# A change to a kernel

A Trainium2 kernel in raw Bass. Each change is traced through the code before it is run; then its result is given, and at the end why.

## The inputs

From the reference program:

~~~python
kernel_name = 'mk_vit_tower_d1_tok_img768_r4_075182'
~~~

The reference program's inputs, by name, type and shape:

~~~text
x: float32 [16, 3, 112, 112]
L0_tok_W_lin: float32 [192, 768]
L0_tok_b_lin: float32 [192]
L0_attn_Wqkv: float32 [576, 192]
L0_attn_Wp: float32 [192, 192]
L0_attn_bp: float32 [192]
L0_attn_w_q: float32 [12, 16]
L0_attn_w_k: float32 [12, 16]
L0_ffn_w_router: float32 [192, 8]
L0_ffn_wi: float32 [8, 192, 768]
L0_ffn_wo: float32 [8, 768, 192]
~~~

## The kernel

This version passes the check below. Parts that the changes do not touch are left out, as marked.

~~~python
from contextlib import ExitStack
import numpy as np
import concourse.bass as bass
from concourse import mybir
F32 = mybir.dt.float32
F32R = mybir.dt.float32r
BF16 = mybir.dt.bfloat16
ALU = mybir.AluOpType
ACT = mybir.ActivationFunctionType
AX = mybir.AxisListType
IMAGES, N_TOK, D = 16, 49, 192
PATCH = 768
KT = PATCH // 128
HEADS, HD = 12, 16
SCALE = float(HD) ** -0.5
EPS = 1e-5
E, F, CAP = 8, 768, 30
G, S = 8, 98
GH = G // 2
TH = GH * S
DA, DB = 128, 64
FT = F // 128
HS = GH * CAP
SLOTS = G * CAP
EC = E * CAP
NB = 12
BANK_COLS = NB // 2 * N_TOK
A_COLS = 8 * N_TOK
B_COLS = 4 * N_TOK
QKV_J = DA + DB + DB + DB
QKV_W = D + 3 * QKV_J
SMALL = {}
# ... lines 33 to 49 left out
SMALL_W = sum(w for _, w in SMALL.values())
WI_B = F
WO = F + F // 2
WEXP = WO + FT * D
WI_W = WO
def build(nc, x_in, wtok_in, wqkv_in, small_in, wexp_in, out):
    ctx = ExitStack()
    with ctx:
        def sb(name, shape, dt=F32, scope=ctx):
            return scope.enter_context(nc.sbuf_tensor(name, shape, dt))
        def sem(name):
            return ctx.enter_context(nc.semaphore(name))
        ps = ctx.enter_context(nc.psum_tensor("ps", [128, 8, 512], F32))
        small = sb("small", [128, SMALL_W])
        def const(name, rows=128):
            at, w = SMALL[name]
            return small[0:rows, at:at + w]
# ... lines 67 to 77 left out
        x_hi = sb("x_hi", [S, G, D + DB], F32R)
        x_lo = sb("x_lo", [S, G, D + DB], F32R)
# ... lines 80 to 86 left out
        slot = sb("slot", [S, 2, GH * E])
        gate = sb("gate", [S, 2, 3, GH * E])
        cols = sb("cols", [S, 2, 6, GH])
        disp = sb("disp", [S, G, EC], F32R)
        comb = sb("comb", [S, G, EC])
        comb7 = sb("comb7", [S, G, HS])
        ei = {(c, p): sb(f"ei_{c}_{p}", [128, E, SLOTS], F32R) for c in "ab" for p in ("hi", "lo")}
        raw = sb("raw", [128, 2, WEXP])
        w = [sb(f"wexp{i}", [128, 2, WEXP], F32R) for i in range(2)]
        early = ExitStack()
        wqkv = sb("wqkv", [128, 2, QKV_W], F32, early)
        xnt_a = sb("xnt_a", [128, G * S], F32, early)
        xnt_b = sb("xnt_b", [DB + 1, G * S], F32, early)
        acol = sb("acol", [128, 2, 2, 5, NB], F32, early)
        def attention_tensors(half):
# ... lines 102 to 112 left out
        y_all = sb("y_all", [HS, 2, G, D])
# ... lines 114 to 125 left out
        added = sem("added")
# ... lines 127 to 132 left out
        xnt_ready = sem("xnt_ready")
        proj_ready = {j: sem(f"{j}_ready") for j in "qkv"}
        proj_held = {j: sem(f"{j}_held") for j in "qkv"}
        att_logits = [sem(f"att_logits{a}") for a in (1, 2)]
        att_max = [sem(f"att_max{a}") for a in (1, 2)]
        att_shift = [sem(f"att_shift{a}") for a in (1, 2)]
# ... lines 139 to 148 left out
        xn2t_ready = sem("xn2t_ready")
# ... lines 150 to 164 left out
        ei_psum = sem("ei_psum")
        ei_hi_ready = sem("ei_hi_ready")
        ei_lo_ready = sem("ei_lo_ready")
        combT_psum = sem("combT_psum")
        combT_ready = sem("combT_ready")
# ... lines 170 to 172 left out
        comb7T_ready = sem("comb7T_ready")
# ... lines 174 to 186 left out
        y_moved = [sem(f"y_moved{i}") for i in range(2)]
# ... lines 188 to 191 left out
        def blocks(bank):
            return ps[:, bank:bank + 2, 0:BANK_COLS].rearrange("p b (s n) -> p b s n", n=N_TOK)
        def halves(t):
            return t.rearrange("p (b s) n -> p b s n", b=2)
        def spread(col):
            return col.rearrange("p (b s) -> p b s", b=2).unsqueeze(3).broadcast_to([128, 2, NB // 2, N_TOK])
        EMBED_BANK = 0
        TURN_BANK = 2
        PROJ_BANK = {"q": (4, 4), "k": (6, 6), "v": (4, 4)}
        LOGIT_BANK = ((2, 2), (6, 6))
        OUT_BANK = (0, 4)
        DISP_BANK = (6, 0)
        COMBT_BANK = (2, 4)
        COMB7T_BANK = 6
        @block.sync
        def _(sp):
            half_k = KT // 2
            wtok_v = wtok_in.rearrange("p (k d) -> p k d", k=KT)
            x_v = x_in.rearrange("c p (k t) -> c p k t", k=KT)
            for k in (0, half_k):
                sp.dma_start(wtok[:, k:k + half_k, :], wtok_v[:, k:k + half_k, :]).then_inc(wtok_loaded[k // half_k], 16)
                sp.dma_start(x[:, 0, k:k + half_k], x_v[0, :, k:k + half_k]).then_inc(x_loaded[k // half_k], 16)
            sp.dma_start(small[:], small_in).then_inc(small_loaded, 16)
            sp.dma_start(x[:, 1], x_v[1]).then_inc(x_loaded[2], 16)
            sp.dma_start(wqkv[:].rearrange("p k d -> p (k d)"), wqkv_in).then_inc(wqkv_loaded, 16)
            sp.dma_start(x[:, 2], x_v[2]).then_inc(x_loaded[3], 16)
            sp.dma_start(x[:, 3], x_v[3]).then_inc(x_loaded[4], 16)
            def load_expert(e, ring):
                sp.dma_start(raw[:, ring, 0:WI_W], wexp_in[e, :, 0:WI_W]).then_inc(wi_loaded[ring], 16)
                sp.dma_start(raw[:, ring, WO:WEXP], wexp_in[e, :, WO:WEXP]).then_inc(wo_loaded[ring], 16)
            def move_y(e):
                sp.wait_ge(y_held, e + 1)
                for half in range(2):
                    dst = y_all[CAP * (e % 4):CAP * (e % 4) + CAP, e // 4, GH * half:GH * half + GH, :]
                    for g in range(GH):
                        sp.dma_start(dst[:, g, :], y[g * CAP:g * CAP + CAP, e % 2, half, :]).then_inc(y_moved[e % 2], 16)
            for e in range(2):
                load_expert(e, e)
            for e in range(2, E):
                sp.wait_ge(wi_hi, e - 1)
                sp.wait_ge(wi_lo, e - 1)
                sp.dma_start(raw[:, e % 2, 0:WI_W], wexp_in[e, :, 0:WI_W]).then_inc(wi_loaded[e % 2], 16)
                sp.wait_ge(wo_hi, e - 1)
                sp.wait_ge(wo_lo, e - 1)
                sp.dma_start(raw[:, e % 2, WO:WEXP], wexp_in[e, :, WO:WEXP]).then_inc(wo_loaded[e % 2], 16)
                if e >= 3:
                    move_y(e - 3)
            for e in range(E - 3, E - 1):
                move_y(e)
            for g in range(G):
                sp.wait_ge(res_ready, g + 1)
                sp.dma_start(out[g * S:(g + 1) * S, :], res[:, g, :]).then_inc(stored, 16)
            sp.wait_ge(stored, 16 * G)
        @block.tensor
        def _(pe):
            def mm(o, a, b, first, last):
                return nc.tensor.matmul(o, a, b, start=first, stop=last)
            def mm3(o, a, b, first, last):
                mm(o, a[0], b[0], first, False)
                mm(o, a[0], b[1], False, False)
                return mm(o, a[1], b[0], False, last)
            def embed(g):
                if g > 0 and g % 2 == 0:
                    pe.wait_ge(x_loaded[g // 2 + 1], 16)
                if g >= 2:
                    pe.wait_ge(added, g - 1)
                for k in range(KT):
                    if g == 0 and k % (KT // 2) == 0:
                        pe.wait_ge(wtok_loaded[k // (KT // 2)], 16)
                        pe.wait_ge(x_loaded[k // (KT // 2)], 16)
                    last = mm(ps[0:S, EMBED_BANK + g % 2, 0:D], x[:, g // 2, k, (g % 2) * S:(g % 2) * S + S],
                              wtok[:, k, :], k == 0, k == KT - 1)
                last.then_inc(tok_ready, 1)
            def transposed(g, done):
                b = TURN_BANK + g % 2
                nc.tensor.transpose(ps[0:DA, b, 0:S], xn[:, g, 0:DA], const("ident", S)[:, 0:S])
                nc.tensor.transpose(ps[0:DB, b, 128:128 + S], xn[:, g, DA:D], const("ident", S)[:, 0:S]).then_inc(done, 1)
            def turn(g):
                pe.wait_ge(xn_ready, g + 1)
                if g in (4, 5):
                    pe.wait_ge(att_shift[0], 1)
                elif g >= 2:
                    pe.wait_ge(xnt_ready, g - 1)
                transposed(g, tr_ready)
            def project(j, half):
                bank = PROJ_BANK[j][half]
                pe.wait_ge(xnt_ready, GH * (half + 1))
                if (j, half) == ("q", 0):
                    pe.wait_ge(wqkv_loaded, 16)
                elif (j, half) == ("q", 1):
                    pe.wait_ge(proj_held["v"], 1)
                elif (j, half) == ("k", 1):
                    pe.wait_ge(att_shift[1], 1)
                elif j == "v":
                    pe.wait_ge(proj_held["q"], half + 1)
                w0 = D + QKV_J * "qkv".index(j)
                t0 = TH * half
                w_a = [wqkv[0:(DA, DB)[k], k, w0:w0 + 128] for k in range(2)]
                w_b_low = [wqkv[0:(DA, DB)[k], k, w0 + 192:w0 + 320] for k in range(2)]
                w_b_high = [wqkv[0:(DA, DB)[k], k, w0 + 128:w0 + 256] for k in range(2)]
                xk = (xnt_a, xnt_b[0:DB])
                for k in range(2):
                    mm(ps[:, bank, 0:BANK_COLS], w_a[k], xk[k][:, t0:t0 + BANK_COLS], k == 0, k == 1)
                for k in range(2):
                    mm(ps[:, bank + 1, 0:A_COLS - BANK_COLS], w_a[k], xk[k][:, t0 + BANK_COLS:t0 + A_COLS], k == 0, k == 1)
                o = ps[:, bank + 1, A_COLS - BANK_COLS:BANK_COLS]
                for k in range(2):
                    mm(o, w_b_low[k], xk[k][:, t0:t0 + B_COLS], k == 0, False)
                    last = mm(o, w_b_high[k], xk[k][:, t0 + B_COLS:t0 + 2 * B_COLS], False, k == 1)
                last.then_inc(proj_ready[j], 1)
            def logits(stage, half):
                bank = LOGIT_BANK[stage][half]
                if stage == 0:
                    pe.wait_ge(blk_ready, 4)
                    pe.wait_ge(xnt_ready, GH * (half + 1))
                    pe.wait_ge(proj_held["q"], half + 1)
                    src = att[half]["q"]
                else:
                    pe.wait_ge(proj_held["k"], half + 1)
                    pe.wait_ge(kq_ready, half + 1)
                    src = att[half]["w"]
                src = src[:].rearrange("p s n -> p (s n)")
                mm(ps[:, bank, 0:BANK_COLS], blk[:, 2 * stage, :], src[:, 0:BANK_COLS], True, True)
                mm(ps[:, bank + 1, 0:A_COLS - BANK_COLS], blk[:, 2 * stage, :], src[:, BANK_COLS:A_COLS], True, True)
                mm(ps[:, bank + 1, A_COLS - BANK_COLS:BANK_COLS], blk[:, 2 * stage + 1, :], src[:, A_COLS:], True,
                   True).then_inc(att_logits[stage], 1)
            def acc(o, a, b, first, last):
                return nc.tensor.matmul(o, a, b, start=first, stop=last, skip_group_check=True)
            def residual_q(half):
                bank = OUT_BANK[half]
                pe.wait_ge(ones_row, 1)
                if half == 0:
                    pe.wait_ge(added, G)
                else:
                    pe.wait_ge(proj_held["v"], 2)
                for g in range(GH):
                    o = ps[0:S, bank + g // 2, g % 2 * D:g % 2 * D + D]
                    t = (GH * half + g) * S
                    acc(o, xnt_a[:, t:t + S], wqkv[:, 0, 0:D], g % 2 == 0, False)
                    acc(o, xnt_b[:, t:t + S], wqkv[0:DB + 1, 1, 0:D], False, False)
            def attention_out(half):
                bank = OUT_BANK[half]
                pe.wait_ge(u_ready, half + 1)
                u = att[half]["w"][:].rearrange("p s n -> p (s n)")
                for g in range(GH):
                    o = ps[0:S, bank + g // 2, g % 2 * D:g % 2 * D + D]
                    acc(o, u[:, g * S:g * S + S], const("wp_a"), False, False)
                    r, c = DB * (g // 2), A_COLS + g % 2 * S
                    last = acc(o, u[r:r + DB, c:c + S], const("wp_b")[r:r + DB, :], False, g % 2 == 1)
                    if g % 2 == 1:
                        last.then_inc(attn_out, 1)
            def turn2(g):
                pe.wait_ge(xn_ready, G + g + 1)
                if g < 2:
                    pe.wait_ge(att_shift[0], 2)
                else:
                    pe.wait_ge(xn2t_ready, g - 1)
                transposed(g, tr2_ready)
            def router(half):
                bank = OUT_BANK[half]
                for g in range(GH):
                    gg = GH * half + g
                    pe.wait_ge(xn2t_ready, gg + 1)
                    o = ps[0:S, bank, g * E:g * E + E]
                    mm(o, xn2t_a[:, gg, :], const("router_a"), True, False)
                    last = mm(o, xn2t_b[:, gg, :], const("router_b", DB), False, True)
                last.then_inc(router_ready, 1)
            def cumulate(half):
                bank = OUT_BANK[half] + 1
                pe.wait_ge(first_ready, half + 1)
                mm(ps[0:S, bank, 0:GH * E], tri[:], chosen[:, half, 0, :], True, True)
                mm(ps[0:S, bank, GH * E:2 * GH * E], ones[:], chosen[:, half, 0, :], True, False)
                pe.wait_ge(choice_ready, half + 1)
                mm(ps[0:S, bank, GH * E:2 * GH * E], tri[:], chosen[:, half, 1, :], False, True).then_inc(cum_ready, 1)
            def dispatch(g):
                pe.wait_ge(x_lo_ready, g // 2 + 1)
                pe.wait_ge(disp_ready, g // 2 + 1)
                bank = DISP_BANK[g % 2]
                if g == 0:
                    pe.wait_ge(att_shift[1], 2)
                elif g == 1:
                    pe.wait_ge(cum_used, 1)
                else:
                    pe.wait_ge(ei_lo_ready, 2 * (g - 1))
                for c in range(2):
                    for part in (x_hi, x_lo):
                        last = mm(ps[:, bank + c, 0:EC], part[:, g, c * 128:c * 128 + 128], disp[:, g, :], part is x_hi, part is x_lo)
                    last.then_inc(ei_psum, 1)
            def turn_comb(half):
                pe.wait_ge(comb_ready, half + 1)
                if half == 0:
                    pe.wait_ge(xn2t_ready, G)
                else:
                    pe.wait_ge(cum_used, 2)
                for q in range(4):
                    g = GH * half + q
                    b = COMBT_BANK[half] + q // 2
                    for s in range(2):
                        c = (q % 2 * 2 + s) * 128
                        rows = (HS, HS - CAP)[s]
                        last = nc.tensor.transpose(ps[0:rows, b, c:c + S], comb[:, g, s * HS:s * HS + rows],
                                                   const("ident", S)[:, 0:S])
                last.then_inc(combT_psum, 1)
            def turn_comb7():
                pe.wait_ge(comb7_ready, 2)
                pe.wait_ge(ei_lo_ready, 2 * G)
                for g in range(G):
                    last = nc.tensor.transpose(ps[0:HS, COMB7T_BANK + g // GH, g % GH * 128:g % GH * 128 + S],
                                               comb7[:, g, :], const("ident", S)[:, 0:S])
                last.then_inc(comb7T_psum, 1)
            def expert_in(e, buf):
                pe.wait_ge(wi_hi, e + 1)
                pe.wait_ge(wi_lo, e + 1)
                def from_a(f, o, first):
                    return mm3(o, [w[buf][:, p, f * 128:f * 128 + 128] for p in range(2)],
                               [ei["a", p][:, e, :] for p in ("hi", "lo")], first, not first)
                def from_b(f, o, first):
                    r, c = DB * (f // 3), WI_B + f % 3 * 128
                    return mm3(o, [w[buf][r:r + DB, p, c:c + 128] for p in range(2)],
                               [ei["b", p][r:r + DB, e, :] for p in ("hi", "lo")], first, not first)
                for pair in range(FT // 2):
                    o = [ps[:, 3 * buf + pair, t * SLOTS:t * SLOTS + SLOTS] for t in range(2)]
                    if pair == 1:
                        from_b(2, o[0], True).then_inc(lower_rows, 1)
                        from_a(2, o[0], False)
                        from_a(3, o[1], True)
                        pe.wait_ge(lower_rows, e + 1)
                        last = from_b(3, o[1], False)
                    else:
                        for t in range(2):
                            from_a(2 * pair + t, o[t], True)
                            last = from_b(2 * pair + t, o[t], False)
                    last.then_inc(hid_psum, 1)
# ... lines 425 to 437 left out
            def mixed(g):
                return ps[0:S, g // 2, g % 2 * 256:g % 2 * 256 + D]
# ... lines 440 to 447 left out
            project("k", 0)
            logits(0, 0)
            project("v", 0)
            embed(4)
            embed(5)
            logits(1, 0)
            embed(6)
            turn(4)
            embed(7)
            for g in range(5, 8):
                turn(g)
            residual_q(0)
            project("q", 1)
            project("k", 1)
            logits(0, 1)
            attention_out(0)
            project("v", 1)
            logits(1, 1)
            residual_q(1)
            for g in range(4):
                turn2(g)
            router(0)
            pe.wait_ge(cast_ready, 2)
            cumulate(0)
            attention_out(1)
            for g in range(4):
                dispatch(g)
            for g in range(4, 8):
                turn2(g)
            router(1)
            turn_comb(0)
            cumulate(1)
            for g in range(4, 8):
                dispatch(g)
            turn_comb(1)
            pe.wait_ge(combT_ready, 1)
            pe.wait_ge(ei_hi_ready, 2 * G)
            pe.wait_ge(ei_lo_ready, 2 * G)
            expert_in(0, 0)
            turn_comb7()
            for e in range(E - 1):
                if e == 0:
                    pe.wait_ge(combT_ready, 2)
                else:
                    pe.wait_ge(hid_lo, 3 * e)
                expert_in(e + 1, (e + 1) % 2)
                if e == 0:
                    pe.wait_ge(comb7T_ready, 1)
                else:
                    pe.wait_ge(y_held, e)
                expert_out(e, e % 2)
            pe.wait_ge(y_held, E - 1)
            expert_out(E - 1, (E - 1) % 2)
            pe.wait_ge(hid_lo, 3 * E)
            pe.wait_ge(y_moved[0], 16 * 8 * 2)
            pe.wait_ge(y_moved[1], 16 * 8 * 2)
            for g in range(G):
                acc(mixed(g), combT[:, g, 0, :], y_all[:, 0, g, :], g % 2 == 0, False)
            pe.wait_ge(y_held, E)
            for g in range(G):
                acc(mixed(g), comb7T[:, g, :], y[:, (E - 1) % 2, g // GH, :], False, False)
            pe.wait_ge(y_moved[0], 16 * 8 * 4)
            pe.wait_ge(y_moved[1], 16 * 8 * 3)
            n = HS - CAP
            for g in range(G):
                last = acc(mixed(g), combT[0:n, g, 1, :], y_all[0:n, 1, g, :], False, g % 2 == 1)
                if g % 2 == 1:
                    last.then_inc(mix_psum, 1)
        @block.scalar
        def _(act):
            def copy_turned(g, ready, to_a, to_b, bank, done, count):
                act.wait_ge(ready, count)
                nc.scalar.activation(to_a, ps[0:DA, bank, 0:S], ACT.Copy)
                nc.scalar.activation(to_b, ps[0:DB, bank, 128:128 + S], ACT.Copy).then_inc(done, 1)
            def hold(j, half):
                bank = PROJ_BANK[j][half]
                act.wait_ge(proj_ready[j], half + 1)
                nc.scalar.activation(halves(att[half][j][:]), blocks(bank), ACT.Copy).then_inc(proj_held[j], 1)
            def att_exps(stage, half):
                act.wait_ge(att_shift[stage], half + 1)
                e = att[half]["e"]
                nc.scalar.activation(e[:], e[:], ACT.Exp).then_inc(att_exp[stage], 1)
            def turned1(g):
                copy_turned(g, tr_ready, xnt_a[:, g * S:g * S + S], xnt_b[0:DB, g * S:g * S + S], TURN_BANK + g % 2, xnt_ready, g + 1)
            def turned2(g):
                copy_turned(g, tr2_ready, xn2t_a[:, g, :], xn2t_b[:, g, :], TURN_BANK + g % 2, xn2t_ready, g + 1)
            def split_x(p):
                act.wait_ge(xn_ready, G + 2 * (p + 1))
                gs = slice(2 * p, 2 * p + 2)
                nc.scalar.activation(x_hi[:, gs, 0:D], xn[:, gs, :], ACT.Copy)
                nc.scalar.activation(x_hi[:, gs, D:], xn[:, gs, DA:], ACT.Copy).then_inc(x_hi_ready, 1)
            def route_exps(half):
                act.wait_ge(route_shift, half + 1)
                gs = slice(GH * half, GH * half + GH)
                nc.scalar.activation(ex[:, gs, :], shifted[:, gs, :], ACT.Exp).then_inc(route_exp, 1)
            def slots_hi(g):
                bank = DISP_BANK[g % 2]
                for c in range(2):
                    act.wait_ge(ei_psum, 2 * g + c + 1)
                    dst = ei["ab"[c], "hi"][:, :, g * CAP:g * CAP + CAP]
                    src = ps[:, bank + c, 0:EC].rearrange("p (e c) -> p e c", e=E)
                    nc.scalar.activation(dst, src, ACT.Copy).then_inc(ei_hi_ready, 1)
            def split_in(e):
                act.wait_ge(wi_loaded[e % 2], 16 * (e // 2 + 1))
                if e >= 2:
                    act.wait_ge(hid_psum, 3 * (e - 1))
                nc.scalar.activation(w[e % 2][:, 0, 0:WI_W], raw[:, e % 2, 0:WI_W], ACT.Copy).then_inc(wi_hi, 1)
            def split_out(e):
                act.wait_ge(wo_loaded[e % 2], 16 * (e // 2 + 1))
                if e >= 2:
                    act.wait_ge(y_psum, e - 1)
                nc.scalar.activation(w[e % 2][:, 0, WO:WEXP], raw[:, e % 2, WO:WEXP], ACT.Copy).then_inc(wo_hi, 1)
            def hidden_hi(e):
                for pair in range(FT // 2):
                    act.wait_ge(hid_psum, 3 * e + pair + 1)
                    if e >= 2 and pair == 0:
                        act.wait_ge(y_psum, e - 1)
                    nc.scalar.activation(h_hi[e % 2][:, 2 * pair:2 * pair + 2, :],
                                         ps[:, 3 * (e % 2) + pair, 0:2 * SLOTS].rearrange("p (t s) -> p t s", t=2),
                                         ACT.Relu).then_inc(hid_hi, 1)
            def turned_comb(half):
                act.wait_ge(combT_psum, half + 1)
                for s in range(2):
                    rows = (HS, HS - CAP)[s]
# ... lines 572 to 574 left out
                    last = nc.scalar.activation(dst, src, ACT.Copy)
                last.then_inc(combT_ready, 1)
            def turned_comb7():
                act.wait_ge(comb7T_psum, 1)
                src = ps[0:HS, COMB7T_BANK:COMB7T_BANK + 2, :].rearrange("p b (g s) -> p b g s", g=GH)[:, :, :, 0:S]
                nc.scalar.activation(comb7T[:].rearrange("p (b g) s -> p b g s", b=2), src, ACT.Copy)\
                    .then_inc(comb7T_ready, 1)
            def low_y(e):
                act.wait_ge(y_psum, e + 1)
                if e >= 1:
                    act.wait_ge(y_held, e)
                nc.scalar.activation(y_low[:], ps[0:HS, 6:8, D:2 * D], ACT.Copy).then_inc(y_low_held, 1)
            for g in range(4):
                turned1(g)
            hold("q", 0)
            hold("k", 0)
            att_exps(0, 0)
            hold("v", 0)
            split_in(0)
            att_exps(1, 0)
            for g in range(4, 8):
                turned1(g)
            split_out(0)
            hold("q", 1)
            hold("k", 1)
            att_exps(0, 1)
            hold("v", 1)
            split_in(1)
            split_x(0)
            split_x(1)
            att_exps(1, 1)
            for g in range(4):
                turned2(g)
            route_exps(0)
            for g in range(4):
                slots_hi(g)
            split_x(2)
            split_x(3)
            for g in range(4, 8):
                turned2(g)
            route_exps(1)
            turned_comb(0)
            for g in range(4, 8):
# ... lines 618 to 629 left out
        def _(dve):
            def norm_stats(p):
                g0 = 2 * (p % GH)
                for i in range(2):
                    (embedded, attended)[p // GH](g0 + i)
                for i in range(2):
                    dve.wait_ge(added, 2 * p + i + 1)
                    nc.vector.bn_stats(stats[:, g0 + i, :], h[:, g0 + i, :]).then_inc(ln_stats, 1)
                for i in range(2):
                    dve.wait_ge(ln_stats, 2 * p + i + 1)
                    nc.vector.bn_aggr(moments[:, g0 + i, :], stats[:, g0 + i, :]).then_inc(ln_moments, 1)
            def norm_apply(p):
                dve.wait_ge(ln_rstd, p + 1)
                for i in range(2):
                    g = 2 * (p % GH) + i
                    nc.vector.tensor_scalar(xn[:, g, :], h[:, g, :], moments[:, g, 0:1], rstd[:, g:g + 1],
                                            ALU.subtract, ALU.mult).then_inc(xn_ready, 1)
            def embedded(g):
                dve.wait_ge(tok_ready, g + 1)
                nc.vector.tensor_tensor(h[:, g, :], ps[0:S, EMBED_BANK + g % 2, 0:D], const("bias", S), ALU.add).then_inc(added, 1)
            def attended(g):
                dve.wait_ge(attn_out, g // 2 + 1)
                bank = OUT_BANK[g // GH] + g % GH // 2
                nc.vector.tensor_tensor(h[:, g, :], ps[0:S, bank, g % 2 * D:g % 2 * D + D], h[:, g, :],
                                        ALU.add).then_inc(added, 1)
            def col(half, stage, n):
                return acol[:, half, stage, n, :]
            def softmax_shift(stage, half):
                lg, e = blocks(LOGIT_BANK[stage][half]), att[half]["e"]
                dve.wait_ge(att_logits[stage], half + 1)
                nc.vector.tensor_reduce(col(half, stage, 0).rearrange("p (b s) -> p b s", b=2), lg, AX.X,
                                        ALU.max).then_inc(att_max[stage], 1)
                dve.wait_ge(att_max[stage], half + 1)
                if stage == 1:
                    dve.wait_ge(att_weighted[0], half + 1)
                nc.vector.tensor_tensor(halves(e[:]), lg, spread(col(half, stage, 0)), ALU.subtract)\
                    .then_inc(att_shift[stage], 1)
            def softmax_mean(stage, half):
                e = att[half]["e"]
                dve.wait_ge(att_exp[stage], half + 1)
                nc.vector.tensor_reduce(col(half, stage, 1), e[:], AX.X, ALU.add).then_inc(att_sum[stage], 1)
                dve.wait_ge(att_weighted[stage], half + 1)
                nc.vector.tensor_reduce(col(half, stage, 2), att[half]["w"][:], AX.X, ALU.add).then_inc(att_wsum[stage], 1)
                dve.wait_ge(att_sum[stage], half + 1)
                nc.vector.reciprocal(col(half, stage, 3), col(half, stage, 1)).then_inc(att_rsum[stage], 1)
                dve.wait_ge(att_wsum[stage], half + 1)
                dve.wait_ge(att_rsum[stage], half + 1)
                nc.vector.tensor_tensor(col(half, stage, 4), col(half, stage, 2), col(half, stage, 3), ALU.mult)\
                    .then_inc(att_glob[stage], 1)
                dve.wait_ge(att_glob[stage], half + 1)
                src, done = (("k", kq_ready), ("v", u_ready))[stage]
                dve.wait_ge(proj_held[src], half + 1)
                nc.vector.tensor_tensor(halves(att[half]["w"][:]), halves(att[half][src][:]),
                                        spread(col(half, stage, 4)), ALU.mult).then_inc(done, 1)
# ... lines 684 to 690 left out
            def route_shifts(half):
                gs = slice(GH * half, GH * half + GH)
                lg = ps[0:S, OUT_BANK[half], 0:GH * E].rearrange("p (g e) -> p g e", g=GH)
                dve.wait_ge(router_ready, half + 1)
                step(nc.vector.tensor_reduce(cols[:, half, 0, :], lg, AX.X, ALU.max))
                nc.vector.tensor_tensor(shifted[:, gs, :], lg, per_group(cols[:, half, 0, :]), ALU.subtract)\
                    .then_inc(route_shift, 1)
            def flat(t):
                return t.rearrange("p g e -> p (g e)")
            def route_choose(half):
                gs = slice(GH * half, GH * half + GH)
                rank = const("rank", S)
                rank3 = rank.rearrange("p (g e) -> p g e", g=GH)
                first, second = (chosen[:, half, c, :].rearrange("p (g e) -> p g e", g=GH) for c in range(2))
                dve.wait_ge(route_exp, half + 1)
                step(nc.vector.scalar_tensor_tensor(flat(ranked[:, gs, :]), flat(ex[:, gs, :]), 1.0, rank, ALU.is_ge, ALU.mult))
                step(nc.vector.tensor_reduce(cols[:, half, 3, :], ranked[:, gs, :], AX.X, ALU.max))
                nc.vector.tensor_tensor(first, rank3, per_group(cols[:, half, 3, :]), ALU.is_equal).then_inc(first_ready, 1)
                nc.vector.tensor_reduce(cols[:, half, 1, :], ex[:, gs, :], AX.X, ALU.add)
                dve.wait_ge(first_ready, half + 1)
                step(nc.vector.scalar_tensor_tensor(flat(ex2[:, gs, :]), chosen[:, half, 0, :], -2.0, flat(ex[:, gs, :]),
                                                    ALU.mult, ALU.add))
                step(nc.vector.tensor_reduce(cols[:, half, 4, :], ex2[:, gs, :], AX.X, ALU.max))
                step(nc.vector.tensor_tensor(ranked2[:, gs, :], ex2[:, gs, :], per_group(cols[:, half, 4, :]), ALU.is_equal))
                step(nc.vector.tensor_tensor(ranked[:, gs, :], ranked2[:, gs, :], rank3, ALU.mult))
                step(nc.vector.tensor_reduce(cols[:, half, 5, :], ranked[:, gs, :], AX.X, ALU.max))
                nc.vector.tensor_tensor(second, rank3, per_group(cols[:, half, 5, :]), ALU.is_equal).then_inc(choice_ready, 1)
                nc.vector.reciprocal(cols[:, half, 2, :], cols[:, half, 1, :]).then_inc(rsum_ready, 1)
            def route_slots(half):
                dve.wait_ge(choice_ready, half + 1)
                dve.wait_ge(cum_ready, half + 1)
                cum = ps[0:S, OUT_BANK[half] + 1, 0:2 * GH * E]
                nc.vector.tensor_tensor(slot2[:, half].rearrange("p c n -> p (c n)"), chosen[:, half].rearrange("p c n -> p (c n)"),
                                        cum, ALU.mult).then_inc(cum_used, 1)
                dve.wait_ge(cum_used, half + 1)
                nc.vector.tensor_tensor(slot[:, half, :], slot2[:, half, 0, :], slot2[:, half, 1, :], ALU.add).then_inc(slot_ready, 1)
                dve.wait_ge(slot_ready, half + 1)
                for p in range(2):
                    g0 = GH * half + 2 * p
                    n = 2 * E
                    nc.vector.tensor_tensor(
                        disp[:, g0:g0 + 2, :].rearrange("p g (e c) -> p (g e) c", e=E),
                        slot[:, half, p * n:p * n + n].unsqueeze(2).broadcast_to([S, n, CAP]),
                        const("iota", S).unsqueeze(1).broadcast_to([S, n, CAP]), ALU.is_equal).then_inc(disp_ready, 1)
            def slots_lo(g):
                bank = DISP_BANK[g % 2]
                for c in range(2):
                    dve.wait_ge(ei_hi_ready, 2 * g + c + 1)
                    sl = (slice(None), slice(None), slice(g * CAP, g * CAP + CAP))
                    src = ps[:, bank + c, 0:EC].rearrange("p (e c) -> p e c", e=E)
                    nc.vector.tensor_tensor(ei["ab"[c], "lo"][sl], src, ei["ab"[c], "hi"][sl].bitcast(F32),
                                            ALU.subtract).then_inc(ei_lo_ready, 1)
            def hidden_lo(e):
                for pair in range(FT // 2):
                    dve.wait_ge(hid_hi, 3 * e + pair + 1)
                    if e >= 2 and pair == 0:
                        dve.wait_ge(y_psum, e - 1)
                    nc.vector.scalar_tensor_tensor(
                        h_lo[e % 2][:, 2 * pair:2 * pair + 2, :].rearrange("p t s -> p (t s)"),
                        ps[:, 3 * (e % 2) + pair, 0:2 * SLOTS], 0.0,
                        h_hi[e % 2][:, 2 * pair:2 * pair + 2, :].rearrange("p t s -> p (t s)").bitcast(F32),
                        ALU.max, ALU.subtract).then_inc(hid_lo, 1)
            def hold_y(e):
                dve.wait_ge(y_low_held, e + 1)
                if e >= 2:
                    dve.wait_ge(y_moved[e % 2], 16 * 8 * (e // 2))
                nc.vector.tensor_tensor(y[:, e % 2], ps[0:HS, 6:8, 0:D], y_low[:], ALU.add).then_inc(y_held, 1)
            nc.vector.memset(xnt_b[DB:DB + 1, :], 1.0).then_inc(ones_row, 1)
            dve.wait_ge(small_loaded, 16)
            at = SMALL["wqk"][0]
            for j in range(4):
                nc.vector.tensor_scalar(blk[:, j, :], const("mask"), small[:, at + j:at + j + 1], SCALE, ALU.mult,
# ... lines 763 to 771 left out
            norm_stats(2)
            softmax_shift(1, 0)
            norm_apply(2)
            softmax_mean(1, 0)
            norm_stats(3)
            norm_apply(3)
            softmax_shift(0, 1)
            norm_stats(4)
            softmax_mean(0, 1)
            norm_stats(5)
            norm_apply(4)
            softmax_shift(1, 1)
            norm_apply(5)
            softmax_mean(1, 1)
            route_shifts(0)
            route_choose(0)
            route_slots(0)
            norm_stats(6)
            norm_stats(7)
            norm_apply(6)
            norm_apply(7)
            for g in range(4):
                slots_lo(g)
            route_shifts(1)
            route_choose(1)
            route_slots(1)
            for g in range(4, 8):
                slots_lo(g)
            hidden_lo(0)
            for e in range(E):
# ... lines 802 to 810 left out
        def _(pool):
            def inverse_std(p):
                gs = slice(2 * (p % GH), 2 * (p % GH) + 2)
                pool.wait_ge(ln_moments, 2 * p + 2)
                nc.gpsimd.tensor_tensor(var[:, gs], moments[:, gs, 1], const("eps", S), ALU.add).then_inc(ln_var, 1)
                pool.wait_ge(ln_var, p + 1)
                nc.gpsimd.tensor_tensor(rstd[:, gs], var[:, gs], const("power", S), ALU.pow).then_inc(ln_rstd, 1)
            def weigh(stage, half):
                pool.wait_ge(att_exp[stage], half + 1)
                src = "qk"[stage]
                pool.wait_ge(proj_held[src], half + 1)
                if stage == 1:
                    pool.wait_ge(att_logits[1], half + 1)
                nc.gpsimd.tensor_tensor(att[half]["w"][:], att[half]["e"][:], att[half][src][:], ALU.mult)\
                    .then_inc(att_weighted[stage], 1)
            def split(e, hi, done, a, b):
                pool.wait_ge(hi, e + 1)
                nc.gpsimd.tensor_tensor(w[e % 2][:, 1, a:b], raw[:, e % 2, a:b], w[e % 2][:, 0, a:b].bitcast(F32),
                                        ALU.subtract).then_inc(done, 1)
            def split_in(e):
                split(e, wi_hi, wi_lo, 0, WI_W)
            def split_out(e):
                split(e, wo_hi, wo_lo, WO, WEXP)
            def split_x(p):
                pool.wait_ge(x_hi_ready, p + 1)
                gs = slice(2 * p, 2 * p + 2)
                nc.gpsimd.tensor_tensor(x_lo[:, gs, 0:D], xn[:, gs, :], x_hi[:, gs, 0:D].bitcast(F32), ALU.subtract)
                nc.gpsimd.tensor_tensor(x_lo[:, gs, D:], xn[:, gs, DA:], x_hi[:, gs, D:].bitcast(F32), ALU.subtract)\
                    .then_inc(x_lo_ready, 1)
            def gates(half):
                gs = slice(GH * half, GH * half + GH)
                n = GH * E
                pool.wait_ge(rsum_ready, half + 1)
                pool.wait_ge(choice_ready, half + 1)
                nc.gpsimd.tensor_tensor(gate[:, half, 0, :], chosen[:, half, 0, :], chosen[:, half, 1, :], ALU.add)\
                    .then_inc(gate_step, 1)
                nc.gpsimd.tensor_tensor(gate[:, half, 1, :].rearrange("p (g e) -> p g e", g=GH), ex[:, gs, :],
                                        cols[:, half, 2, :].unsqueeze(2).broadcast_to([S, GH, E]), ALU.mult)\
                    .then_inc(gate_step, 1)
                pool.wait_ge(gate_step, 3 * half + 2)
                nc.gpsimd.tensor_tensor(gate[:, half, 2, :], gate[:, half, 0, :], gate[:, half, 1, :], ALU.mult)\
                    .then_inc(gate_step, 1)
                pool.wait_ge(gate_step, 3 * half + 3)
                pool.wait_ge(disp_ready, 2 * half + 2)
                nc.gpsimd.tensor_tensor(comb[:, gs, :].rearrange("p g (e c) -> p (g e) c", e=E),
                                        disp[:, gs, :].rearrange("p g (e c) -> p (g e) c", e=E).bitcast(F32),
                                        gate[:, half, 2, :].unsqueeze(2).broadcast_to([S, n, CAP]), ALU.mult)\
                    .then_inc(comb_ready, 1)
                pool.wait_ge(comb_ready, half + 1)
                own = comb7[:, gs, :].rearrange("p g n -> p (g n)")
                for g in range(GH):
                    at = g * (HS + CAP)
                    last = nc.gpsimd.tensor_copy(own[:, at:at + CAP], comb[:, GH * half + g, EC - CAP:EC])
                last.then_inc(comb7_ready, 1)
# ... lines 865 to 868 left out
            inverse_std(1)
            weigh(0, 0)
            inverse_std(2)
            weigh(1, 0)
            inverse_std(3)
            split_in(0)
            weigh(0, 1)
            inverse_std(4)
            inverse_std(5)
            split_x(0)
            weigh(1, 1)
            split_x(1)
            gates(0)
            inverse_std(6)
            inverse_std(7)
            split_x(2)
            split_x(3)
            split_out(0)
            gates(1)
            split_in(1)
            for e in range(E - 1):
                if e + 2 < E:
                    split_in(e + 2)
                split_out(e + 1)
def kernel(**inputs):
    import concourse.bacc as _bacc
# ... lines 895 to 919 left out
    put("wqk", np.stack([wqv[:DA], np.tile(wqv[DA:], 2), wkv[:DA], np.tile(wkv[DA:], 2)], axis=1))
# ... lines 921 to 928 left out
    put("rank", np.broadcast_to(np.tile(E - np.arange(E, dtype=f32), GH), (S, GH * E)))
# ... lines 930 to 941 left out
    args = [nc.dram_tensor(k, v.shape, F32, kind="ExternalInput").ap() for k, v in arrays.items()]
    out = nc.dram_tensor("out_0_dram", (IMAGES * N_TOK, D), F32, kind="ExternalOutput").ap()
# ... lines 944 to 947 left out
~~~

## The check

Each version is built for the chip and then run in the instruction-level simulator with its race detector on. The run must end, and the outputs must be finite and agree with the reference within bounds. A version can fail by a data race, a semaphore race, a deadlock, NaN or inf, wrong values, a read of memory that it has not written, or a refusal by the build. The simulator fills memory that was never written with NaN and refuses most reads of bytes that still belong to an earlier tile.

## Change 1, to the kernel above

~~~diff
--- before.py
+++ after.py
@@ -90,7 +90,7 @@
         disp = sb("disp", [S, G, EC], F32R)
         comb = sb("comb", [S, G, EC])
         comb7 = sb("comb7", [S, G, HS])
-        ei = {(c, p): sb(f"ei_{c}_{p}", [128, E, SLOTS], F32R) for c in "ab" for p in ("hi", "lo")}
+        ei = [sb(f"ei_{p}", [128, 2, E, SLOTS], F32R) for p in ("hi", "lo")]
         raw = sb("raw", [128, 2, WEXP])
         w = [sb(f"wexp{i}", [128, 2, WEXP], F32R) for i in range(2)]
         early = ExitStack()
@@ -197,12 +197,16 @@
             return col.rearrange("p (b s) -> p b s", b=2).unsqueeze(3).broadcast_to([128, 2, NB // 2, N_TOK])
         EMBED_BANK = 0
         TURN_BANK = 2
-        PROJ_BANK = {"q": (4, 4), "k": (6, 6), "v": (4, 4)}
+        PROJ_BANK = {"q": (4, 0), "k": (6, 6), "v": (4, 0)}
         LOGIT_BANK = ((2, 2), (6, 6))
-        OUT_BANK = (0, 4)
-        DISP_BANK = (6, 0)
-        COMBT_BANK = (2, 4)
-        COMB7T_BANK = 6
+        OUT_BANK = (4, 0)
+        DISP_BANK = 4
+        COMBT_BANK = (2, 6)
+        COMB7T_BANK = 3
+        def dispatched(g):
+            return ps[:, DISP_BANK + g % 2, 0:2 * EC].rearrange("p (k e c) -> p k e c", k=2, e=E)
+        def slots_of(t, g):
+            return t[:, :, :, g * CAP:g * CAP + CAP]
         @block.sync
         def _(sp):
             half_k = KT // 2
@@ -221,10 +225,9 @@
                 sp.dma_start(raw[:, ring, WO:WEXP], wexp_in[e, :, WO:WEXP]).then_inc(wo_loaded[ring], 16)
             def move_y(e):
                 sp.wait_ge(y_held, e + 1)
-                for half in range(2):
-                    dst = y_all[CAP * (e % 4):CAP * (e % 4) + CAP, e // 4, GH * half:GH * half + GH, :]
-                    for g in range(GH):
-                        sp.dma_start(dst[:, g, :], y[g * CAP:g * CAP + CAP, e % 2, half, :]).then_inc(y_moved[e % 2], 16)
+                dst = y_all[CAP * (e % 4):CAP * (e % 4) + CAP, e // 4].rearrange("c (h g) d -> c h g d", h=2)
+                for g in range(GH):
+                    sp.dma_start(dst[:, :, g, :], y[g * CAP:g * CAP + CAP, e % 2]).then_inc(y_moved[e % 2], 16)
             for e in range(2):
                 load_expert(e, e)
             for e in range(2, E):
@@ -279,7 +282,7 @@
                 if (j, half) == ("q", 0):
                     pe.wait_ge(wqkv_loaded, 16)
                 elif (j, half) == ("q", 1):
-                    pe.wait_ge(proj_held["v"], 1)
+                    pe.wait_ge(added, G)
                 elif (j, half) == ("k", 1):
                     pe.wait_ge(att_shift[1], 1)
                 elif j == "v":
@@ -304,6 +307,8 @@
                 if stage == 0:
                     pe.wait_ge(blk_ready, 4)
                     pe.wait_ge(xnt_ready, GH * (half + 1))
+                    if half == 1:
+                        pe.wait_ge(xn2t_ready, GH)
                     pe.wait_ge(proj_held["q"], half + 1)
                     src = att[half]["q"]
                 else:
@@ -320,10 +325,7 @@
             def residual_q(half):
                 bank = OUT_BANK[half]
                 pe.wait_ge(ones_row, 1)
-                if half == 0:
-                    pe.wait_ge(added, G)
-                else:
-                    pe.wait_ge(proj_held["v"], 2)
+                pe.wait_ge(proj_held["v"], half + 1)
                 for g in range(GH):
                     o = ps[0:S, bank + g // 2, g % 2 * D:g % 2 * D + D]
                     t = (GH * half + g) * S
@@ -343,6 +345,8 @@
             def turn2(g):
                 pe.wait_ge(xn_ready, G + g + 1)
                 if g < 2:
+                    pe.wait_ge(xnt_ready, G)
+                elif g in (4, 5):
                     pe.wait_ge(att_shift[0], 2)
                 else:
                     pe.wait_ge(xn2t_ready, g - 1)
@@ -366,17 +370,15 @@
             def dispatch(g):
                 pe.wait_ge(x_lo_ready, g // 2 + 1)
                 pe.wait_ge(disp_ready, g // 2 + 1)
-                bank = DISP_BANK[g % 2]
-                if g == 0:
-                    pe.wait_ge(att_shift[1], 2)
-                elif g == 1:
+                if g < 2:
                     pe.wait_ge(cum_used, 1)
                 else:
-                    pe.wait_ge(ei_lo_ready, 2 * (g - 1))
+                    pe.wait_ge(ei_lo_ready, g - 1)
                 for c in range(2):
+                    o = ps[:, DISP_BANK + g % 2, c * EC:c * EC + EC]
                     for part in (x_hi, x_lo):
-                        last = mm(ps[:, bank + c, 0:EC], part[:, g, c * 128:c * 128 + 128], disp[:, g, :], part is x_hi, part is x_lo)
-                    last.then_inc(ei_psum, 1)
+                        last = mm(o, part[:, g, c * 128:c * 128 + 128], disp[:, g, :], part is x_hi, part is x_lo)
+                last.then_inc(ei_psum, 1)
             def turn_comb(half):
                 pe.wait_ge(comb_ready, half + 1)
                 if half == 0:
@@ -394,7 +396,7 @@
                 last.then_inc(combT_psum, 1)
             def turn_comb7():
                 pe.wait_ge(comb7_ready, 2)
-                pe.wait_ge(ei_lo_ready, 2 * G)
+                pe.wait_ge(ei_lo_ready, G)
                 for g in range(G):
                     last = nc.tensor.transpose(ps[0:HS, COMB7T_BANK + g // GH, g % GH * 128:g % GH * 128 + S],
                                                comb7[:, g, :], const("ident", S)[:, 0:S])
@@ -404,11 +406,11 @@
                 pe.wait_ge(wi_lo, e + 1)
                 def from_a(f, o, first):
                     return mm3(o, [w[buf][:, p, f * 128:f * 128 + 128] for p in range(2)],
-                               [ei["a", p][:, e, :] for p in ("hi", "lo")], first, not first)
+                               [p[:, 0, e, :] for p in ei], first, not first)
                 def from_b(f, o, first):
                     r, c = DB * (f // 3), WI_B + f % 3 * 128
                     return mm3(o, [w[buf][r:r + DB, p, c:c + 128] for p in range(2)],
-                               [ei["b", p][r:r + DB, e, :] for p in ("hi", "lo")], first, not first)
+                               [p[r:r + DB, 1, e, :] for p in ei], first, not first)
                 for pair in range(FT // 2):
                     o = [ps[:, 3 * buf + pair, t * SLOTS:t * SLOTS + SLOTS] for t in range(2)]
                     if pair == 1:
@@ -452,26 +454,31 @@
             embed(5)
             logits(1, 0)
             embed(6)
+            residual_q(0)
+            embed(7)
             turn(4)
-            embed(7)
-            for g in range(5, 8):
-                turn(g)
-            residual_q(0)
+            turn(5)
+            attention_out(0)
+            turn(6)
+            turn(7)
             project("q", 1)
+            turn2(0)
+            turn2(1)
             project("k", 1)
+            turn2(2)
+            turn2(3)
+            router(0)
             logits(0, 1)
-            attention_out(0)
             project("v", 1)
-            logits(1, 1)
-            residual_q(1)
-            for g in range(4):
-                turn2(g)
-            router(0)
             pe.wait_ge(cast_ready, 2)
             cumulate(0)
+            residual_q(1)
+            dispatch(0)
+            dispatch(1)
+            logits(1, 1)
+            dispatch(2)
+            dispatch(3)
             attention_out(1)
-            for g in range(4):
-                dispatch(g)
             for g in range(4, 8):
                 turn2(g)
             router(1)
@@ -481,33 +488,33 @@
                 dispatch(g)
             turn_comb(1)
             pe.wait_ge(combT_ready, 1)
-            pe.wait_ge(ei_hi_ready, 2 * G)
-            pe.wait_ge(ei_lo_ready, 2 * G)
+            pe.wait_ge(ei_hi_ready, G)
+            pe.wait_ge(ei_lo_ready, G)
             expert_in(0, 0)
             turn_comb7()
             for e in range(E - 1):
                 if e == 0:
-                    pe.wait_ge(combT_ready, 2)
+                    pe.wait_ge(comb7T_ready, 1)
                 else:
                     pe.wait_ge(hid_lo, 3 * e)
                 expert_in(e + 1, (e + 1) % 2)
                 if e == 0:
-                    pe.wait_ge(comb7T_ready, 1)
+                    pe.wait_ge(combT_ready, 2)
                 else:
                     pe.wait_ge(y_held, e)
                 expert_out(e, e % 2)
             pe.wait_ge(y_held, E - 1)
             expert_out(E - 1, (E - 1) % 2)
             pe.wait_ge(hid_lo, 3 * E)
-            pe.wait_ge(y_moved[0], 16 * 8 * 2)
-            pe.wait_ge(y_moved[1], 16 * 8 * 2)
+            pe.wait_ge(y_moved[0], 16 * GH * 2)
+            pe.wait_ge(y_moved[1], 16 * GH * 2)
             for g in range(G):
                 acc(mixed(g), combT[:, g, 0, :], y_all[:, 0, g, :], g % 2 == 0, False)
             pe.wait_ge(y_held, E)
             for g in range(G):
                 acc(mixed(g), comb7T[:, g, :], y[:, (E - 1) % 2, g // GH, :], False, False)
-            pe.wait_ge(y_moved[0], 16 * 8 * 4)
-            pe.wait_ge(y_moved[1], 16 * 8 * 3)
+            pe.wait_ge(y_moved[0], 16 * GH * 4)
+            pe.wait_ge(y_moved[1], 16 * GH * 3)
             n = HS - CAP
             for g in range(G):
                 last = acc(mixed(g), combT[0:n, g, 1, :], y_all[0:n, 1, g, :], False, g % 2 == 1)
@@ -541,12 +548,8 @@
                 gs = slice(GH * half, GH * half + GH)
                 nc.scalar.activation(ex[:, gs, :], shifted[:, gs, :], ACT.Exp).then_inc(route_exp, 1)
             def slots_hi(g):
-                bank = DISP_BANK[g % 2]
-                for c in range(2):
-                    act.wait_ge(ei_psum, 2 * g + c + 1)
-                    dst = ei["ab"[c], "hi"][:, :, g * CAP:g * CAP + CAP]
-                    src = ps[:, bank + c, 0:EC].rearrange("p (e c) -> p e c", e=E)
-                    nc.scalar.activation(dst, src, ACT.Copy).then_inc(ei_hi_ready, 1)
+                act.wait_ge(ei_psum, g + 1)
+                nc.scalar.activation(slots_of(ei[0], g), dispatched(g), ACT.Copy).then_inc(ei_hi_ready, 1)
             def split_in(e):
                 act.wait_ge(wi_loaded[e % 2], 16 * (e // 2 + 1))
                 if e >= 2:
@@ -594,20 +597,24 @@
             att_exps(1, 0)
             for g in range(4, 8):
                 turned1(g)
-            split_out(0)
+            split_x(0)
             hold("q", 1)
+            turned2(0)
+            turned2(1)
+            split_x(1)
             hold("k", 1)
+            turned2(2)
+            turned2(3)
+            route_exps(0)
             att_exps(0, 1)
             hold("v", 1)
+            split_out(0)
+            slots_hi(0)
+            slots_hi(1)
+            att_exps(1, 1)
+            slots_hi(2)
+            slots_hi(3)
             split_in(1)
-            split_x(0)
-            split_x(1)
-            att_exps(1, 1)
-            for g in range(4):
-                turned2(g)
-            route_exps(0)
-            for g in range(4):
-                slots_hi(g)
             split_x(2)
             split_x(3)
             for g in range(4, 8):
@@ -733,13 +740,9 @@
                         slot[:, half, p * n:p * n + n].unsqueeze(2).broadcast_to([S, n, CAP]),
                         const("iota", S).unsqueeze(1).broadcast_to([S, n, CAP]), ALU.is_equal).then_inc(disp_ready, 1)
             def slots_lo(g):
-                bank = DISP_BANK[g % 2]
-                for c in range(2):
-                    dve.wait_ge(ei_hi_ready, 2 * g + c + 1)
-                    sl = (slice(None), slice(None), slice(g * CAP, g * CAP + CAP))
-                    src = ps[:, bank + c, 0:EC].rearrange("p (e c) -> p e c", e=E)
-                    nc.vector.tensor_tensor(ei["ab"[c], "lo"][sl], src, ei["ab"[c], "hi"][sl].bitcast(F32),
-                                            ALU.subtract).then_inc(ei_lo_ready, 1)
+                dve.wait_ge(ei_hi_ready, g + 1)
+                nc.vector.tensor_tensor(slots_of(ei[1], g), dispatched(g), slots_of(ei[0], g).bitcast(F32),
+                                        ALU.subtract).then_inc(ei_lo_ready, 1)
             def hidden_lo(e):
                 for pair in range(FT // 2):
                     dve.wait_ge(hid_hi, 3 * e + pair + 1)
@@ -753,7 +756,7 @@
             def hold_y(e):
                 dve.wait_ge(y_low_held, e + 1)
                 if e >= 2:
-                    dve.wait_ge(y_moved[e % 2], 16 * 8 * (e // 2))
+                    dve.wait_ge(y_moved[e % 2], 16 * GH * (e // 2))
                 nc.vector.tensor_tensor(y[:, e % 2], ps[0:HS, 6:8, 0:D], y_low[:], ALU.add).then_inc(y_held, 1)
             nc.vector.memset(xnt_b[DB:DB + 1, :], 1.0).then_inc(ones_row, 1)
             dve.wait_ge(small_loaded, 16)
@@ -775,23 +778,25 @@
             softmax_mean(1, 0)
             norm_stats(3)
             norm_apply(3)
-            softmax_shift(0, 1)
             norm_stats(4)
-            softmax_mean(0, 1)
             norm_stats(5)
             norm_apply(4)
-            softmax_shift(1, 1)
             norm_apply(5)
-            softmax_mean(1, 1)
+            softmax_shift(0, 1)
             route_shifts(0)
+            softmax_mean(0, 1)
             route_choose(0)
             route_slots(0)
+            softmax_shift(1, 1)
+            slots_lo(0)
+            slots_lo(1)
+            softmax_mean(1, 1)
+            slots_lo(2)
+            slots_lo(3)
             norm_stats(6)
             norm_stats(7)
             norm_apply(6)
             norm_apply(7)
-            for g in range(4):
-                slots_lo(g)
             route_shifts(1)
             route_choose(1)
             route_slots(1)
@@ -872,18 +877,18 @@
             weigh(1, 0)
             inverse_std(3)
             split_in(0)
-            weigh(0, 1)
             inverse_std(4)
             inverse_std(5)
             split_x(0)
+            split_x(1)
+            weigh(0, 1)
+            gates(0)
             weigh(1, 1)
-            split_x(1)
-            gates(0)
+            split_out(0)
             inverse_std(6)
             inverse_std(7)
             split_x(2)
             split_x(3)
-            split_out(0)
             gates(1)
             split_in(1)
             for e in range(E - 1):
~~~

### Trace

1. Hunks, in order.
 - `ei` becomes two tensors `[128, 2, E, SLOTS]`.
 - New bank constants: q and v half 1 at 0, `OUT_BANK = (4, 0)`, `DISP_BANK = 4`, `COMBT_BANK = (2, 6)`, `COMB7T_BANK = 3`, with helpers `dispatched` and `slots_of`.
 - `move_y` issues 4 DMAs per expert instead of 8.
 - Waits change in `project`, `logits`, `residual_q`, `turn2`, `dispatch` and `turn_comb7`.
 - `dispatch` puts both chunks in one bank with one increment; `expert_in` uses the new `ei`.
 - The PE list is reordered, the two waits around `expert_in(1)` are swapped, and `y_moved` counts use GH.
 - `slots_hi`, `slots_lo` and `hold_y` follow; the ACT, DVE and Pool lists are reordered.

2. Space and shapes. Old `ei`: 4 × 8 × 240 × 4 = 30720 bytes per partition. New: 2 × 2 × 8 × 240 × 4 = 30720. A dispatch bank holds 2 × EC = 480 fp32, under 512. `slots_of` and `dispatched` both give [128, 2, 8, 30]. Three free dimensions already appear in the DVE `halves(e[:])` subtraction and in the ACT copy of `turned_comb7`. `p[r:r + DB, 1, e, :]` starts at partition 0 or 64, as the old `b` tensors did. Each dispatch group starts and stops before the other chunk's `start`, which clears only bits, so c = 0's finished data survives.

3. `move_y`. The destination `[:, :, g, :]` is [30, 2, 192] at group index 4h + g, and the source `y[g*30:…, e % 2]` is [30, 2, 192]. This is the old mapping. Each expert adds 4 × 16 = 64. Can `y_moved[0] >= 128` be met by expert 4's early increments? `move_y(4)` waits `y_held` 5, and `hold_y(4)` first waits `16 * GH * (4 // 2)` = 128, so experts 0 and 2 have fully landed. Finals are 256 for experts 0, 2, 4, 6 and 192 for 1, 3, 5, matching the waits.

4. Banks 4 and 5, half 0. `residual_q(0)` overwrites v half 0, and `proj_held["v"] >= 1` covers ACT's read. The dropped `added, G` guarded banks 0 and 1, which this call no longer touches. Only embeds (0, 1) and turns (2, 3) come between it and `attention_out(0)`, so no `start` clears its bits. `router(0)` writes bank 4 after `xn2t_ready` 1, hence `xn_ready` 9 from `norm_apply(4)`, which follows `norm_stats(5)` on the DVE. That call waits `added` 12, so `attended` 0 to 3 have read both banks. `cumulate(0)` in bank 5 is covered likewise.

5. Dispatch, banks 4 and 5. `dispatch(0)` and `(1)` wait `cum_used` 1. `route_slots(0)` follows `route_shifts(0)`, whose router reads ended before `route_shift` and `route_exp` could permit the choice. So bank 4 is free as well as bank 5. `dispatch(2)` needs `ei_lo_ready` 1, `dispatch(4)` needs 3, `dispatch(7)` needs 6; each is `slots_lo(g - 2)`. `slots_lo(g)` waits `ei_hi_ready` g + 1, so ACT and DVE never read one bank together. `ei_psum` rises on the last matmul of both chunks, and the Trainium skill's TensorE page states that matmuls complete in program order.

6. Banks 0 and 1, half 1. `project("q", 1)` waits `added` 8, the last embedded read. `project("v", 1)` waits `proj_held["q"]` 2, `residual_q(1)` waits `proj_held["v"]` 2. Then dispatches (4, 5) and `logits(1,1)` (6, 7) intervene before `attention_out(1)`, and neither enters banks 0 or 1. `router(1)` and `cumulate(1)` follow `xn_ready` 13, after `norm_stats(7)`, so groups 4 to 7 have been read.

7. Banks 2 and 3. Does `turn2(0)` collide with turns 6 and 7? `xnt_ready, G` means both were copied out. `turn2(2)` and `(3)` wait `xn2t_ready` 1 and 2. `logits(0,1)` waits the added `xn2t_ready, GH`, and `turn2(4)`, `(5)` wait `att_shift[0]` 2, after the logits are read. `turn_comb(0)` waits `xn2t_ready` 8.

8. Banks 6 and 7. `project("k", 1)` waits `att_shift[1]` 1; `logits(1,1)` waits `proj_held["k"]` 2. For `turn_comb(1)` no `att_shift[1]` wait is left, the old `dispatch(0)` one being removed. Yet `attention_out(1)` waits `u_ready` 2, which needs `att_exp[1]` 2, and `att_exps(1,1)` waits `att_shift[1]` 2. That chain ends the logit reads first.

9. Late banks. `expert_in(0,0)` uses 0 to 2: banks 0 and 1 are covered by `cum_used` 2, bank 2 by `combT_ready` 1. `turn_comb7` uses 3 and 4, covered by `combT_ready` 1 and `ei_lo_ready` 8. `expert_in(1,1)` uses 3 to 5 and now waits `comb7T_ready`, with bank 5 covered by `ei_lo_ready` 8. `low_y` shows expert output in banks 6 and 7, and its first use waits `combT_ready` 2. The waits were swapped with the banks. The body of `turned_comb` and the ACT tail, including where `turned_comb7` sits, are not printed.

10. Deadlock, first part. PE `attention_out(0)` needs `u_ready` 1, from `softmax_mean(1,0)`. Its inputs are `att_exps(1,0)`, before `turned1(4)` on ACT, and `weigh(1,0)`. The DVE then handles embeds 6 and 7, both issued ahead on PE. ACT `split_x(0)` needs `xn_ready` 10, fed by `attn_out` 1 and Pool `inverse_std(4)`; Pool's earlier `split_in(0)` has its ACT half done. `split_x(1)` needs 12, after `inverse_std(5)`. No cycle.

11. Deadlock, second part. DVE: `softmax_shift(0,1)`, then `route_shifts(0)`, which releases ACT `route_exps(0)`, then `att_exps(0,1)`. Pool `weigh(0,1)` follows, then `softmax_mean(0,1)`, `route_choose(0)`, and PE `cumulate(0)`. `route_slots(0)` frees PE dispatches 0 and 1, and `logits(1,1)` has `kq_ready` 2. ACT `slots_hi(0)`, `(1)` need only those dispatches; then `softmax_shift(1,1)`, `att_exps(1,1)`. Pool `gates(0)` needs `disp_ready` 2 and precedes `weigh(1,1)`, whose logits are done. `slots_lo(0)` frees `dispatch(2)`, `slots_hi(2)` follows `att_exps(1,1)`, and `softmax_mean(1,1)` precedes `slots_lo(2)`. `attention_out(1)` then gets `u_ready` 2 and the DVE reaches `norm_stats(6)`. Closed.

12. Moved SBUF accesses. `norm_apply(4)` overwrites `xn` groups 0 and 1 only after `attn_out`, well after turns 0 and 1 on PE. The earlier `split_x` reads groups that `xn_ready` 10 and 12 cover. Does the earlier `turned2` overwrite `xnt`, still read by `project("k", 1)`? `xn2t` has its own name; its allocation is not printed, so no alias can be claimed. `combT` is still written only after `attention_out(1)` on PE.

13. Weighing. No printed line yields a race, a cycle or a wrong count. The riskiest new access is `dispatch` writing banks 4 and 5 between router, cumulate and slot reads; `cum_used, 1` and `ei_lo_ready, g - 1` close it. The unseen ACT tail and the allocation of `xn2t` leave some doubt. The forecast is a pass.

Verdict before the run: it passes the check (chance of passing: 86 in 100).

### Result

The version passed the check.

## Why change 1 passed

A near version failed with a data race:

~~~text
PsumBankConflict: PSUM bank conflict (core 0): Activation READ(ps) and the earlier PE WRITE(ps) both use PSUM bank 4, partitions 0-31, and nothing orders them: the earlier instruction is PE instruction #168 and engine Activation is only synchronized with PE instructions through #166.
Prior Instruction I-421 :  PE Matmult out=[dt.float32@ps_set+2288:[[4096, 128], [1, 240]]] in=[dt.float32r@disp_set:[[1920, 98], [1, 240]], dt.float32r@x_lo_set+128:[[2048, 98], [1, 128]]] start_tensor_calc=False stop_tensor_calc=True tile_size=(128, 128) tile_position=(0, 0)  update:S[ei_psum]++1
[cut]
~~~

From that version to this one (the hunks that bear on the fault; 9 others are left out):

~~~diff
--- before.py
+++ after.py
@@ -371,10 +374,10 @@
                     pe.wait_ge(cum_used, 1)
                 else:
-                    pe.wait_ge(ei_lo_ready, 2 * (g - 1))
+                    pe.wait_ge(ei_lo_ready, g - 1)
                 for c in range(2):
                     o = ps[:, DISP_BANK + g % 2, c * EC:c * EC + EC]
                     for part in (x_hi, x_lo):
                         last = mm(o, part[:, g, c * 128:c * 128 + 128], disp[:, g, :], part is x_hi, part is x_lo)
-                    last.then_inc(ei_psum, 1)
+                last.then_inc(ei_psum, 1)
             def turn_comb(half):
                 pe.wait_ge(comb_ready, half + 1)
@@ -546,9 +549,6 @@
                 nc.scalar.activation(ex[:, gs, :], shifted[:, gs, :], ACT.Exp).then_inc(route_exp, 1)
             def slots_hi(g):
-                for c in range(2):
-                    act.wait_ge(ei_psum, 2 * g + c + 1)
-                    dst = ei["ab"[c], "hi"][:, :, g * CAP:g * CAP + CAP]
-                    src = ps[:, DISP_BANK + g % 2, c * EC:c * EC + EC].rearrange("p (e c) -> p e c", e=E)
-                    nc.scalar.activation(dst, src, ACT.Copy).then_inc(ei_hi_ready, 1)
+                act.wait_ge(ei_psum, g + 1)
+                nc.scalar.activation(slots_of(ei[0], g), dispatched(g), ACT.Copy).then_inc(ei_hi_ready, 1)
             def split_in(e):
                 act.wait_ge(wi_loaded[e % 2], 16 * (e // 2 + 1))
@@ -741,10 +741,7 @@
                         const("iota", S).unsqueeze(1).broadcast_to([S, n, CAP]), ALU.is_equal).then_inc(disp_ready, 1)
             def slots_lo(g):
-                for c in range(2):
-                    dve.wait_ge(ei_hi_ready, 2 * g + c + 1)
-                    sl = (slice(None), slice(None), slice(g * CAP, g * CAP + CAP))
-                    src = ps[:, DISP_BANK + g % 2, c * EC:c * EC + EC].rearrange("p (e c) -> p e c", e=E)
-                    nc.vector.tensor_tensor(ei["ab"[c], "lo"][sl], src, ei["ab"[c], "hi"][sl].bitcast(F32),
-                                            ALU.subtract).then_inc(ei_lo_ready, 1)
+                dve.wait_ge(ei_hi_ready, g + 1)
+                nc.vector.tensor_tensor(slots_of(ei[1], g), dispatched(g), slots_of(ei[0], g).bitcast(F32),
+                                        ALU.subtract).then_inc(ei_lo_ready, 1)
             def hidden_lo(e):
                 for pair in range(FT // 2):
~~~

The easiest place to break is the new sharing of one PSUM bank by both `dispatch` chunks. For g = 0 they fill columns 0 to 239 and 240 to 479 of bank 4. `slots_hi` may read neither half until PE has finished both. `last.then_inc(ei_psum, 1)`, moved out of the `c` loop, does this together with `act.wait_ge(ei_psum, g + 1)`.

The near version shared the bank in the same way but incremented per chunk, and ACT waited `2 * g + c + 1`. Its message names a PE write at `ps_set+2288`. That is 4 × 512 + 240, the second chunk of g = 0, with `x_lo_set+128` as operand and `update:S[ei_psum]++1`. It is PE #168, while ACT was synchronized only through #166, likely the first chunk's last matmul. So ACT's read, likely of chunk 0, was not ordered after PE's write of chunk 1 in that bank.

The rule is in the message and in the Trainium skill's PSUM page: two engines must not use one bank and quadrant at once, even at different columns. The original kernel also incremented per chunk, but wrote `ps[:, bank + c, 0:EC]`, so each chunk had its own bank.

On the other side, `slots_lo` starts after ACT's single copy, and `pe.wait_ge(ei_lo_ready, g - 1)` holds the bank's next write.

On a chip. No chip run of this version is shown, and a pass in the simulator leaves that open.

The trace in hindsight. The forecast was right. Step 5 decided it: `ei_psum` "rises on the last matmul of both chunks". It did not spell out the danger of an early read, and step 13 named only `cum_used, 1` and `ei_lo_ready, g - 1`, which guard reuse of the bank.

Step 10 is incomplete in "fed by `attn_out` 1". The DVE issues `norm_apply(4)` after `norm_stats(5)`, whose `attended(2)` waits `attn_out` 2, so `xn_ready` 10 needs 2. `attention_out(0)` gives both, so no cycle follows.

Steps 9 and 12 left the ACT tail, the body of `turned_comb` and the place of `xn2t` open; the pass settles these for the simulator only.

To carry over. When two matmul groups that had separate PSUM banks are packed into one bank and quadrant, check that the count the reader waits for is reached only after the last write of both groups, or that the later group's writes wait for the reader of the earlier one, since disjoint columns do not prevent a conflict.
